# A change to a kernel

A Trainium2 kernel in raw Bass for eight cores. Each change is traced through the code before it is run; then its result is given, and at the end why.

## The inputs

From the reference program:

~~~python
kernel_name = 'mk_audio_tower_d2_tok_audfeat512_r4_4fab04'
~~~

The reference program's inputs, by name, type and shape, before any split over the cores:

~~~text
x: float32 [4, 750, 128]
L0_tok_W_z: float32 [128, 128, 2]
L0_tok_b_z: float32 [128]
L0_tok_W_f: float32 [128, 128, 2]
L0_tok_b_f: float32 [128]
L0_tok_W_o: float32 [128, 128, 2]
L0_tok_b_o: float32 [128]
L0_attn_Wqk: float32 [128, 256]
L0_attn_bqk: float32 [256]
L0_attn_Wv: float32 [128, 128]
L0_attn_bv: float32 [128]
L0_attn_Wo: float32 [128, 128]
L0_attn_bo: float32 [128]
L0_attn_rotations: float32 [8, 4, 16]
L0_ffn_router_w: float32 [128, 4]
L0_ffn_router_b: float32 [4]
L0_ffn_enc_w1: float32 [4, 128, 256]
L0_ffn_enc_b1: float32 [4, 256]
L0_ffn_enc_w2: float32 [4, 256, 256]
L0_ffn_enc_b2: float32 [4, 256]
L0_ffn_enc_g: float32 [4, 256]
L0_ffn_enc_beta: float32 [4, 256]
L0_ffn_attn_in_w: float32 [4, 256, 768]
L0_ffn_attn_in_b: float32 [4, 768]
L0_ffn_attn_out_w: float32 [4, 256, 256]
L0_ffn_attn_out_b: float32 [4, 256]
L0_ffn_lstm_wi_f: float32 [4, 256, 1024]
L0_ffn_lstm_wh_f: float32 [4, 256, 1024]
L0_ffn_lstm_b_f: float32 [4, 1024]
L0_ffn_lstm_wi_b: float32 [4, 256, 1024]
L0_ffn_lstm_wh_b: float32 [4, 256, 1024]
L0_ffn_lstm_b_b: float32 [4, 1024]
L0_ffn_sig_w1: float32 [4, 512, 256]
L0_ffn_sig_b1: float32 [4, 256]
L0_ffn_sig_w2: float32 [4, 256, 256]
L0_ffn_sig_b2: float32 [4, 256]
L0_ffn_tan_w1: float32 [4, 512, 256]
L0_ffn_tan_b1: float32 [4, 256]
L0_ffn_tan_w2: float32 [4, 256, 256]
L0_ffn_tan_b2: float32 [4, 256]
L0_ffn_dec_w1: float32 [4, 256, 256]
L0_ffn_dec_b1: float32 [4, 256]
L0_ffn_dec_w2: float32 [4, 256, 128]
L0_ffn_dec_b2: float32 [4, 128]
L0_ffn_dec_g: float32 [4, 128]
L0_ffn_dec_beta: float32 [4, 128]
L1_attn_W_Q: float32 [128, 128]
L1_attn_W_K: float32 [128, 128]
L1_attn_W_V: float32 [128, 128]
L1_ffn_pos_w: float32 [128, 1, 3]
L1_ffn_pos_b: float32 [128]
L1_ffn_qkv_w: float32 [384, 128]
L1_ffn_qkv_b: float32 [384]
L1_ffn_wo_w: float32 [128, 128]
L1_ffn_wo_b: float32 [128]
~~~

## The kernel

This version passes the check below. Parts that the changes do not touch are left out, as marked.

~~~python
from contextlib import ExitStack
import concourse.bass as bass
from concourse import mybir
ALU = mybir.AluOpType
ACT = mybir.ActivationFunctionType
F32 = mybir.dt.float32
F16 = mybir.dt.float16
BF16 = mybir.dt.bfloat16
AX = mybir.AxisListType.X
P = 128
B, T, E = 1, 749, 4
D_EXPERT = 2 * P
BANK = 512
# ... lines 14 to 39 left out
GATE_COLS = 8
# ... lines 41 to 46 left out
def start_from_one(nc, sems):
    for s in sems:
        for each in s if isinstance(s, list) else (s,):
            for one in each if isinstance(each, list) else (each,):
                nc.gpsimd.sem_inc(one, 1)
# ... lines 52 to 621 left out
def stage_lstm_inputs(nc, o_in, sum_in, w_o, w_i, cols, xw, wh, w_mv, half_scale, w_inv):
# ... lines 623 to 625 left out
    with ExitStack() as ctx:
# ... lines 627 to 638 left out
        x_sb = sb("x", [P, 2, 2, XW, GATE_COLS])
# ... lines 640 to 654 left out
        peak_done, most_done, scale_step, scaled, hi_done, lo_done = (
            sem(n) for n in ("peak_done", "most_done", "scale_step", "scaled", "hi_done", "lo_done"))
# ... lines 657 to 662 left out
        def parts(n):
            d, e = divmod(n, E)
            pairs = w_mv[:, d, e].rearrange("p k j w x -> p (k j) w x")
            return raw[:, n % RAW].rearrange("p (y x) -> p y x", x=GATE_COLS * 32), pairs[:, :, 0], pairs[:, :, 1]
# ... lines 667 to 743 left out
        def _(pool):
            def load(n):
                if n >= RAW:
                    pool.wait_ge(lo_done, n - RAW + 1)
# ... lines 748 to 758 left out
        def _(act):
            act.wait_ge(twice_done, 1)
            for i in range(trips):
# ... lines 762 to 771 left out
                for e in range(E):
                    for n in range(16):
# ... lines 774 to 778 left out
                        if n == 12 and 2 <= job < N + 2:
                            act.wait_ge(scaled, 3 * (job - 1))
                            whole, high, _ = parts(job - 2)
                            nc.scalar.activation(high, whole, ACT.Copy).then_inc(hi_done, 1)
        @block.vector
        def _(dve):
# ... lines 785 to 790 left out
            def scales(n):
# ... lines 792 to 804 left out
                gates = raw[:, n % RAW].rearrange("p (x m c) -> p x m c", m=GATE_COLS, c=32)
                for (m0, m1), doubled in (((0, G_GATE), 1.0), ((G_GATE, O_GATE), 2.0), ((O_GATE, GATE_COLS), 1.0)):
                    nc.vector.tensor_scalar(gates[:, :, m0:m1], gates[:, :, m0:m1], inv, doubled, ALU.mult, ALU.mult).then_inc(scaled, 1)
            def low_parts(n):
                src, hi, lo = parts(n)
                dve.wait_ge(hi_done, n + 1)
                dve.wait_ge(scaled, 3 * n + 3)
                nc.vector.tensor_tensor(lo, src, hi, ALU.subtract).then_inc(lo_done, 1)
# ... lines 813 to 830 left out
            dve.wait_ge(lo_done, N)
# ... lines 832 to 1728 left out
                copy_sums(2 * Q_TILES - 1)
def stage_lstm(nc, w_mv, half_scale, xw, hist):
    SLOT = 16
    PARTS_IN = 2
    WIN = 3 * SLOT
    D = 2
    STARTS = [0] + list(range(8, T, LOAD))
    CHUNK_OF = [(lo, min(hi, T)) for lo, hi in zip(STARTS, STARTS[1:] + [T])]
    N_CHUNKS = len(CHUNK_OF)
    GROUPS = (tuple((0, e) for e in range(3)), tuple((1, e) for e in range(3)), ((0, 3), (1, 3)))
    A, B_, C = range(3)
    N = [len(chains) for chains in GROUPS]
    with ExitStack() as ctx:
        sems = []
        ctx.callback(end_stage, nc, sems)
        def sem(n):
            sems.append(nc.alloc_semaphore(f"lstm_{n}"))
            return sems[-1]
        def each_group(n, shape, dt=F32):
            return [ctx.enter_context(nc.sbuf_tensor(f"lstm_{n}{g}", shape(size), dt)) for g, size in enumerate(N)]
        xw_sb = ctx.enter_context(nc.sbuf_tensor("lstm_xw", [P, 2, D, E, LOAD, GATE_COLS], F32))
        h_st = each_group("h_st", lambda n: [P, n * (2 * WIN + 1) + SLOT], F16)
        zt = each_group("zt", lambda n: [P, 2, GATE_COLS, (PARTS_IN + 1) * SLOT])
        z_sb = each_group("z", lambda n: [P, GATE_COLS * n])
        gates = each_group("gates", lambda n: [P, GATE_COLS * n])
        o_sb = each_group("o", lambda n: [P, 2 * n])
        o_scale = each_group("o_scale", lambda n: [P, 2 * n])
        o_scaled = each_group("o_scaled", lambda n: [P, 2 * n])
        prod = each_group("prod", lambda n: [P, 4 * n])
        tc_sb = each_group("tc", lambda n: [P, 2 * n])
        z_ps = [ctx.enter_context(nc.psum_tensor(f"lstm_z_ps{g}", [P, BANK], F32)) for g in range(len(N))]
        zeroed, scale_kept = sem("zeroed"), sem("scale_kept")
        xw_loaded = [[sem(f"xw_loaded{d}_{k}") for k in range(2)] for d in range(D)]
        xw_put, z_ready, turned, z_done, o_turned, zo_done, tanh_done, o_done, prod_done, c_done, h_factors = (
            [sem(f"{n}{g}") for g in range(len(N))]
            for n in ("xw_put", "z_ready", "turned", "z_done", "o_turned", "zo_done", "tanh_done", "o_done", "prod_done",
                      "c_done", "h_factors"))
        hi_done, now_done, lo_done = ([sem(f"{n}{g}") for g in range(len(N))] for n in ("hi_done", "now_done", "lo_done"))
        block = ctx.enter_context(nc.Block())
        def window(c, k):
            return (2 * c + k) * WIN + c
        def lo_then_hi(g, c, k):
            at = window(c, k) - c
            return h_st[g][:, at:at + 2 * SLOT]
        def hi_alone(g, c, k):
            at = window(c, k) - c + SLOT
            return h_st[g][:, at:at + 2 * SLOT]
        def columns(g, part):
            shifted = h_st[g][:, 0:N[g] * (2 * WIN + 1)].rearrange("p (c x) -> p c x", c=N[g])
            return shifted[:, :, 0:2 * WIN].rearrange("p c (k y) -> p k c y", k=2)[:, :, :, part * SLOT]
        by_chain = lambda x, g: x.rearrange("p (k c) -> p k c", c=N[g])
        def time(d, j):
            return j if d == 0 else T - 1 - j
        def factors(g):
            return by_chain(o_scaled[g][:], g), by_chain(tc_sb[g][:], g)
        def chunk(j):
            return next(n for n, (_, b) in enumerate(CHUNK_OF) if j < b)
        def over_chains(g, one):
            first, second = one(*GROUPS[g][0]), one(*GROUPS[g][1])
            rows, inner = first.ap[0], [list(pair) for pair in first.ap[1:]]
            return bass.AP(first.tensor, first.offset, [list(rows)] + inner + [[second.offset - first.offset, N[g]]])
        def now(g, j):
            return over_chains(g, lambda d, e: hist[:, d, :, time(d, j)].rearrange("p (k e) -> p k e", e=E)[:, :, e])
        def term(g, j):
            i = chunk(j)
            a, b = CHUNK_OF[i]
            return over_chains(g, lambda d, e: xw_sb[:, i % 2, d, e, j - a if d == 0 else b - 1 - j])
        @block.sync
        def _(sp):
            for i, (a, b) in enumerate(CHUNK_OF):
                for d in range(D):
                    if i >= 2:
                        sp.wait_ge(xw_put[d], CHUNK_OF[i - 2][1])
                        sp.wait_ge(xw_put[C], CHUNK_OF[i - 2][1])
                    first = a if d == 0 else T - b
                    sp.dma_start(xw_sb[:, i % 2, d, :, 0:b - a], xw[d].rearrange("e p t g -> p e t g")[:, :, first:first + b - a]
                                 ).then_inc(xw_loaded[d][i % 2], 16)
        @block.tensor
        def _(pe):
            pe.wait_ge(zeroed, 2 * len(N))
# ... lines 1809 to 1827 stand in the diff
            def put(g, j):
                i = chunk(j)
                if j == CHUNK_OF[i][0]:
                    for d in sorted({d for d, _ in GROUPS[g]}):
                        pool.wait_ge(xw_loaded[d][i % 2], 16 * (i // 2 + 1))
                nc.gpsimd.tensor_copy(zt[g][:, j % 2, :, PARTS_IN * SLOT:PARTS_IN * SLOT + N[g]], term(g, j)).then_inc(xw_put[g], 1)
            def out_factor(g, j):
                pool.wait_ge(o_done[g], j + 1)
                nc.gpsimd.tensor_tensor(o_scaled[g][:], o_sb[g][:], o_scale[g][:], ALU.mult).then_inc(h_factors[g], 1)
            def keep(g, j):
                o, tc = factors(g)
                pool.wait_ge(h_factors[g], 2 * j + 2)
                nc.gpsimd.tensor_tensor(now(g, j), o, tc, ALU.mult).then_inc(now_done[g], 1)
            def low(g, j):
                pool.wait_ge(hi_done[g], 1)
                nc.gpsimd.sem_inc(hi_done[g], -1)
                pool.wait_ge(now_done[g], j + 1)
                nc.gpsimd.tensor_tensor(columns(g, 0), now(g, j), columns(g, 1), ALU.subtract).then_inc(lo_done[g], 1)
            for j in range(2):
                for g in range(len(N)):
                    put(g, j)
            for j in range(T):
                if j:
                    keep(C, j - 1)
                    low(C, j - 1)
                out_factor(A, j)
                if j and j + 1 < T:
                    put(C, j + 1)
                keep(A, j)
                low(A, j)
                if j + 2 < T:
                    put(A, j + 2)
                out_factor(B_, j)
                keep(B_, j)
                low(B_, j)
                if j + 2 < T:
                    put(B_, j + 2)
                out_factor(C, j)
            keep(C, T - 1)
            for g in range(len(N)):
                pool.wait_ge(now_done[g], T)
        @block.scalar
        def _(act):
            def gate_tanh(g, j):
                act.wait_ge(z_done[g], j + 1)
                nc.scalar.activation(gates[g][:, 0:O_GATE * N[g]], z_sb[g][:, 0:O_GATE * N[g]], ACT.Tanh, scale=0.5).then_inc(tanh_done[g], 1)
            def out_gate(g, j):
                act.wait_ge(zo_done[g], j + 1)
                nc.scalar.activation(o_sb[g][:], z_sb[g][:, O_GATE * N[g]:], ACT.Sigmoid).then_inc(o_done[g], 1)
            def cell_tanh(g, j):
                act.wait_ge(c_done[g], j + 1)
                nc.scalar.activation(tc_sb[g][:], gates[g][:, O_GATE * N[g]:], ACT.Tanh, scale=0.5).then_inc(h_factors[g], 1)
            for j in range(T):
                if j:
                    cell_tanh(C, j - 1)
                for g in (A, B_):
                    gate_tanh(g, j)
                    out_gate(g, j)
                    cell_tanh(g, j)
                gate_tanh(C, j)
                out_gate(C, j)
            cell_tanh(C, T - 1)
        @block.vector
        def _(dve):
            def turn(g, j, m0, m1):
                return nc.vector.transpose(zt[g][:, j % 2, m0:m1, 0:PARTS_IN * SLOT], z_ps[g][:, m0 * 32:m1 * 32])
            def total(g, j, m0, m1):
                terms = zt[g][:, j % 2, m0:m1].rearrange("p m (x n) -> p m n x", n=SLOT)[:, :, 0:N[g]]
                return nc.vector.tensor_reduce(z_sb[g][:, m0 * N[g]:m1 * N[g]].rearrange("p (m c) -> p m c", c=N[g]), terms, AX, ALU.add)
            def gate_turn(g, j):
                dve.wait_ge(z_ready[g], j + 1)
                turn(g, j, 0, O_GATE).then_inc(turned[g], 1)
            def gate_total(g, j):
                dve.wait_ge(turned[g], j + 1)
                total(g, j, 0, O_GATE).then_inc(z_done[g], 1)
            def out_turn(g, j):
                if j + 1 < T:
                    dve.wait_ge(xw_put[g], j + 2)
                turn(g, j, O_GATE, GATE_COLS).then_inc(o_turned[g], 1)
            def out_total(g, j):
                dve.wait_ge(o_turned[g], j + 1)
                total(g, j, O_GATE, GATE_COLS).then_inc(zo_done[g], 1)
            def products(g, j):
                dve.wait_ge(tanh_done[g], j + 1)
                nc.vector.scalar_tensor_tensor(prod[g][:], gates[g][:, 0:4 * N[g]], 1.0, gates[g][:, 4 * N[g]:8 * N[g]], ALU.add, ALU.mult
                                               ).then_inc(prod_done[g], 1)
            def cell(g, j):
                dve.wait_ge(prod_done[g], j + 1)
                nc.vector.scalar_tensor_tensor(gates[g][:, 6 * N[g]:8 * N[g]], prod[g][:, 2 * N[g]:4 * N[g]], 0.5, prod[g][:, 0:2 * N[g]],
                                               ALU.mult, ALU.add).then_inc(c_done[g], 1)
            def high(g, j):
                o, tc = factors(g)
                dve.wait_ge(h_factors[g], 2 * j + 2)
                nc.vector.tensor_tensor(columns(g, 1), o, tc, ALU.mult).then_inc(hi_done[g], 2 if j + 1 < T else 1)
            for g, chains in enumerate(GROUPS):
                nc.vector.memset(h_st[g][:], 0.0).then_inc(zeroed, 1)
                nc.vector.memset(gates[g][:], 0.0).then_inc(zeroed, 1)
                for c, (d, e) in enumerate(chains):
                    nc.vector.tensor_scalar(by_chain(o_scale[g][:], g)[:, :, c], half_scale[:, d].rearrange("p (k e) -> p k e", e=E)[:, :, e],
                                            2.0, None, ALU.mult).then_inc(scale_kept, 1)
# ... lines 1928 to 1934 stand in the diff
            for j in range(T):
                gate_turn(A, j)
                gate_total(A, j)
# ... lines 1938 to 1943 stand in the diff
                gate_turn(B_, j)
                high(A, j)
                gate_total(B_, j)
                out_turn(B_, j)
                out_total(B_, j)
                products(B_, j)
                gate_turn(C, j)
                cell(B_, j)
                gate_total(C, j)
                out_turn(C, j)
                high(B_, j)
                products(C, j)
                out_total(C, j)
                cell(C, j)
            high(C, T - 1)
def audio_tower(nc, a, out):
    def scratch(name, shape, dt=F32):
        return nc.dram_tensor(f"scratch_{name}", list(shape), dt, kind="Internal").ap()
    def attention(name, src, w, cols, v_bias, experts, heads, scale, own=None):
        units = experts * B * heads // QUAD
        queries = T if own is None else TH
        q = scratch(f"{name}_q", (units, 3, QUAD * HD, queries), BF16)
        k = scratch(f"{name}_k", (units, 3, QUAD * HD, T), BF16)
        v = scratch(f"{name}_v", (units, T, P))
        o = scratch(f"{name}_o", (units, QUAD * HD, queries))
        sums = scratch(f"{name}_sums", (units, QUAD * HD, queries))
        with ExitStack() as kept:
            early = EarlyUnits(nc, kept, name, q, k, v, units) if own is None else None
            stage_qkv(nc, f"{name}p", src, w, cols, v_bias, q, k, v, experts, heads, scale, own, early)
            if own is not None:
                stage_topk_attention(nc, name, q, k, v, o, sums, a["ident"], units)
            else:
                stage_softmax_attention(nc, name, o, sums, units, early)
        return o, sums
    h0, h1, h2, h3 = (scratch(f"h{n}", (P, B, T)) for n in range(4))
    n0, n1, n2, n3 = (scratch(f"n{n}", (P, B, T)) for n in range(4))
    h_own, n_own = scratch("h_own", (P, TH)), scratch("n_own", (P, TH))
    as_source = lambda n: n.rearrange("(e k p) b t -> e k p b t", e=1, k=1)
    by_batch = lambda pair: [o.rearrange("(b g) r t -> b (g r) t", b=B) for o in pair]
    by_expert = lambda pair: [o.rearrange("(e b g) r t -> e b (g r) t", e=E, b=B) for o in pair]
    stage_tok(nc, a["x"], a["w_tok"], a["b_tok"], h0)
    stage_norm(nc, "norm0", h0, n0)
    o0 = attention("att0", as_source(n0), a["w_qkv0"], a["cols_qkv0"], a["bv0"], 1, 8, 1.0 / 4.0)
    stage_norm(nc, "norm1", h0, n1, *by_batch(o0), a["wo0"], a["cols_o0"], h1)
    enc = scratch("enc", (E, 2, P, B, T))
    stage_encode(nc, n1, a["enc_w1"], a["enc_w2"], a["cols_enc"], enc)
    oe = attention("atte", enc, a["attn_in_w"], a["cols_qkve"], a["bve"], E, 16, 1.0 / 4.0)
    xw = scratch("xw", (2, E, P, T, GATE_COLS))
    recurrent = ExitStack()
    with recurrent:
        keep = lambda name, shape, dt=F32: recurrent.enter_context(nc.sbuf_tensor(f"lstm_{name}", shape, dt))
        w_mv = keep("w_mv", [P, 2, E, 2, 4, 2, GATE_COLS * 32], F16)
        half_scale, w_inv = keep("half_scale", [P, 2, 2 * E]), keep("w_inv", [P, 2 * E])
        stage_lstm_inputs(nc, *by_expert(oe), a["attn_out_w"], (a["wi_f"], a["wi_b"]), a["cols_xw"], xw, a["wh"], w_mv, half_scale, w_inv)
        hist = keep("hist", [P, 2, 2 * E, T])
        stage_lstm(nc, w_mv, half_scale, xw, hist)
        spare = w_mv[:].rearrange("p d e k j w x -> p (d e k j w x)").bitcast(F32)
        stage_decode(nc, hist, spare, w_inv, n1, h1, a["sig_w1"], a["sig_w2"], a["tan_w1"], a["tan_w2"], a["dec_w1"], a["dec_w2"],
                     a["router_w"], a["cols_dec"], h2)
    stage_norm(nc, "norm2", h2, n2)
    stage_retention(nc, n2, h2, a["w_q1"], a["w_k1"], a["w_v1"], a["decay"], h3)
    stage_norm(nc, "norm3", h3, n3, cols=a["cols_o1"], conv=True, pick=a["pick"], n_half=n_own, h_half=h_own)
    o1 = attention("att1", as_source(n3), a["w_qkv1"], a["cols_qkv1"], a["bv1"], 1, 8, float(P) ** -0.5, own=n_own)
    stage_norm(nc, "norm4", h_own.rearrange("p (b t) -> p b t", b=B), None, *by_batch(o1), a["wo1"], a["cols_o1"], out)
def kernel(**inputs):
    import numpy as np
    import concourse.bacc as bacc
    from concourse.bass_utils import run_bass_kernel_spmd as run
    g = {k: np.asarray(v) for k, v in inputs.items()}
    ffn = lambda n: g["L0_ffn_" + n]
    columns = lambda v: v.reshape(-1, P).T
    ecolumns = lambda v: v.reshape(E, -1, P).transpose(0, 2, 1)
    zero = np.zeros((P, 1), np.float32)
    tiles = lambda w: w.reshape(E, 2, P, GATE_COLS, 4, 32).transpose(0, 2, 1, 4, 3, 5).reshape(E, P, -1)
    off = P * (TILES - 1)
    distance = np.abs(np.arange(P)[:, None] - np.arange(off + T)[None] + off)
    decay = (0.96875 ** distance).astype(np.float32)
    taps = ("L0_tok_W_z", "L0_tok_W_f", "L0_tok_W_o")
    arrays = {
        "w_tok": np.stack([g[n].transpose(1, 2, 0) for n in taps], axis=1),
# ... lines 2024 to 2067 left out
~~~

## The check

Each version is built for the chip and then run in the instruction-level simulator with its race detector on. The run must end, and the outputs must be finite and agree with the reference within bounds. A version can fail by a data race, a semaphore race, a deadlock, NaN or inf, wrong values, a read of memory that it has not written, or a refusal by the build. The simulator fills memory that was never written with NaN and refuses most reads of bytes that still belong to an earlier tile. The race detector takes semaphore waits and drains, with what follows from them, as order. Queue order serves between TensorE's matmuls and transposes, except in the row-tile case below; on another engine it does not order a compute instruction's write after an earlier compute instruction's read, whatever the distance. It also counts as data races, when nothing orders them, two engines on one PSUM bank and 32-partition quadrant, reads included; two matmuls from different row tiles of one tiling mode into one bank and quadrant; and two Pool instructions in which different Q7 cores both read or both write the same 16 partitions, the cores being counted from each operand's start partition. A wait on an engine's compute instruction covers its earlier compute instructions. Most reads of SBUF or PSUM bytes last written under another tensor's name are refused, padding included.

## Change 1, to the kernel above

~~~diff
--- before.py
+++ after.py
@@ -1809,19 +1809,21 @@
             with nc.tensor.Fori(0, T):
                 for g, chains in enumerate(GROUPS):
                     pe.wait_ge(hi_done[g], 1)
-                    nc.tensor.sem_inc(hi_done[g], -1)
                     for c, (d, e) in enumerate(chains):
                         for k in range(2):
                             for tile in range(4):
-                                nc.tensor.matmul(z_ps[g][32 * tile:32 * tile + 32, 0:GATE_COLS * 32], hi_alone(g, c, k),
-                                                 w_mv[:, d, e, k, tile, 1], start=(c == 0 and k == 0), stop=False)
+                                mm = nc.tensor.matmul(z_ps[g][32 * tile:32 * tile + 32, 0:GATE_COLS * 32], hi_alone(g, c, k),
+                                                      w_mv[:, d, e, k, tile, 1], start=(c == 0 and k == 0), stop=False)
+                                if (c, k, tile) == (0, 0, 0):
+                                    mm.then_inc(hi_done[g], -1)
                     pe.wait_ge(lo_done[g], 1)
-                    nc.tensor.sem_inc(lo_done[g], -1)
                     for c, (d, e) in enumerate(chains):
                         for k in range(2):
                             for tile in range(4):
                                 mm = nc.tensor.matmul(z_ps[g][32 * tile:32 * tile + 32, 0:GATE_COLS * 32], lo_then_hi(g, c, k),
                                                       w_mv[:, d, e, k, tile, 0], start=False, stop=(c == N[g] - 1 and k == 1))
+                                if (c, k, tile) == (0, 0, 0):
+                                    mm.then_inc(lo_done[g], -1)
                     mm.then_inc(z_ready[g], 1)
         @block.gpsimd
         def _(pool):
@@ -1928,7 +1930,8 @@
             dve.wait_ge(scale_kept, 2 * E)
             dve.wait_ge(zeroed, 2 * len(N))
             for g in range(len(N)):
-                nc.vector.sem_inc(hi_done[g], 1)
+                if g != C:
+                    nc.vector.sem_inc(hi_done[g], 1)
                 nc.vector.sem_inc(lo_done[g], 1)
             for g in range(len(N)):
                 dve.wait_ge(xw_put[g], 1)
@@ -1938,6 +1941,8 @@
                 out_turn(A, j)
                 if j:
                     high(C, j - 1)
+                else:
+                    nc.vector.sem_inc(hi_done[C], 1)
                 out_total(A, j)
                 products(A, j)
                 cell(A, j)
~~~

### Trace

1. The hunks, in order.
 - PE loop, high half: removes `nc.tensor.sem_inc(hi_done[g], -1)` and attaches `then_inc(hi_done[g], -1)` to the matmul with `(c, k, tile) == (0, 0, 0)`.
 - PE loop, low half: the same move for `lo_done[g]`. Banks, operands and the start and stop flags are the same.
 - DVE prologue: the first token of `hi_done[C]` is no longer given there; `lo_done` is still given for all three groups.
 - DVE loop: at j = 0, `nc.vector.sem_inc(hi_done[C], 1)` runs after `out_turn(A, 0)`, in the branch where `high(C, j - 1)` runs at later j.

2. What the move changes in time. The old decrement was executed by the PE sequencer right after its wait. The new one fires when the matmul completes. The PSUM page of the Trainium skill says that updates attached to an engine instruction fire on completion, and that the sequencer waits only for dispatch. PE can therefore run on to a later wait while an old token still stands. Question: can a wait on `hi_done[g]` or `lo_done[g]` see the token of the previous trip?

3. `hi_done[A]`, trips 0 and 1. The prologue sets it to 1. In trip 0 PE waits, issues 24 high matmuls and then 24 low ones, the last raising `z_ready[A]`. It goes through B, then waits on `hi_done[C]`. That token now comes only after `gate_turn(A, 0)`, whose line is `dve.wait_ge(z_ready[g], j + 1)`, here `z_ready[A]` >= 1. `z_ready[A]` is raised by the last matmul of A, and matmuls complete in program order, so both decrements of A have landed by then. Trip 1's `pe.wait_ge(hi_done[A], 1)` follows the C wait on the same sequencer. The value is 0 until `high(A, 0)` adds 2. With the old prologue token for C, nothing printed would have made this order, so the moved increment is what supplies it.

4. `hi_done[A]`, a middle trip, j = 300. PE's wait on `hi_done[C]` in trip 300 is met by `high(C, 299)`, which DVE issues in its own trip 300 after `gate_turn(A, 300)`, hence after `z_ready[A]` >= 301. So A's decrements of trip 300 precede PE's wait for A in trip 301. The last trip, 748, has no following A wait. This closes for A.

5. `hi_done[B]`. Trip j + 1 waits on A first, and that token is `high(A, j)`. In the DVE loop `gate_turn(B_, j)` stands directly before `high(A, j)` and waits for `z_ready[B]` >= j + 1. B's decrement of trip j is therefore seen before the B wait of trip j + 1. At j = 0 the same lines serve.

6. `hi_done[C]`. The wait of trip j + 1 follows the B wait, met by `high(B_, j)`. Before it DVE runs `gate_turn(C, j)`, which waits for `z_ready[C]` >= j + 1. C has 16 high and 16 low matmuls, and the last raises it. This is ordered too. The three arguments lean on one another in a ring: the C wait proves A finished, the A wait proves B, the B wait proves C. The ring starts soundly at trip 0 because every semaphore there holds only its first token and that of `hi_done[C]` comes only after `gate_turn(A, 0)`.

7. `lo_done[g]`. The low wait of trip j + 1 comes after the high wait of the same group, met by `high(g, j)`. That instruction waits for `h_factors[g]` >= 2j + 2, which needs `cell_tanh(g, j)`, `c_done`, `z_done` and so `z_ready[g]` >= j + 1. The low decrement of trip j came before that. Only `low(g, j)` can meet the new wait.

8. The Pool consumer. `high(g, j)` adds 2: one for PE, one for `low(g, j)`. Could PE's slower decrement let Pool take PE's token for the next step? `low(g, j + 1)` comes after `keep(g, j + 1)`, whose `pool.wait_ge(h_factors[g], 2 * j + 2)`, with j + 1 for j, reads 2j + 4. That needs `z_ready[g]` >= j + 2, so PE's decrement for that token is complete. Could PE take Pool's? PE's high wait of trip j + 2 comes after its low wait of trip j + 1, met by `low(g, j)`, which follows Pool's own `sem_inc(hi_done[g], -1)`. Within one step the two consumers see 2 or 1 whichever decrement comes first, and both waits ask for 1, so neither blocks and neither is early.

9. Does DVE add to a semaphore that still holds a token? `high(g, j)` follows `z_ready[g]` >= j + 1, so PE's token is gone; Pool's token of step j - 1 went before `low(g, j - 1)`, which PE waited for before `z_ready[g]` reached j + 1. The value is 0 and becomes 2.

10. Deadlock at the new increment. Before it, DVE needs `z_ready[A]` >= 1, `turned[A]` >= 1 and `xw_put[A]` >= 2. PE's A work needs `zeroed` = 6 and the A tokens, all given before. `put(A, 1)` is in Pool's opening loop, which waits only on `xw_loaded`. Nothing on this way needs C's matmuls. B runs meanwhile on its own first tokens. `gate_turn(C, 0)` stands later on DVE than the increment, and `out_factor(C, 0)` and `gate_tanh(C, 0)` simply come later. No cycle forms.

11. Is the bare `sem_inc` a weak signal? It fires when the DVE sequencer reaches it and says nothing of `out_turn(A, 0)` having finished. What PE needs from it is only the earlier wait on `z_ready[A]`, which the sequencer had passed. The z_ps[A] reads of trip 0 are kept from trip 1's matmuls by `high(A, 0)`, an engine instruction later on DVE; a wait on it covers the transposes. C's first matmuls write a bank not yet read, and read `h_st[C]`, covered by `pe.wait_ge(zeroed, 2 * len(N))`.

12. Counts at the end. `high(g, 748)` adds 1; Pool takes it for A and B, and C keeps 1. Each token is given and taken as often as before, so `end_stage`, whose body is left out, meets the same values.

13. Legality. `then_inc` of 2 on DVE is in the code, and -1 through `sem_inc` is too. A negative step attached to a matmul is new, and the Trainium skill does not say whether it is allowed. No printed line refuses it. The tagged matmul is never the last one, so it does not also carry `z_ready`.

14. Weighing. No stale token, lost token or cycle was found. The riskiest new access is PE's trip-1 wait on `hi_done[A]` against the late decrement of trip 0, closed by the DVE increment of `hi_done[C]` behind `dve.wait_ge(z_ready[g], j + 1)`. What remains is a builder that refuses the negative attached step, or a detector that objects to the late decrement beside Pool's wait. The forecast is a pass.

Verdict before the run: it passes the check (chance of passing: 75 in 100).

### Result

The version passed the check. It also gave the right result on a Trainium2 chip.

## Why change 1 passed

A near version failed with a semaphore race:

~~~text
SemaphoreRace: PE (I-10833) waits for semaphore $139 lstm_hi_done0 >= 1 but is not ordered after PE (I-10834) (decremented it to 0), which can make it false again: on hardware the wait may pass before that, after it, or never.
~~~

From that version to this one:

~~~diff
--- before.py
+++ after.py
@@ -1931,5 +1931,6 @@
             dve.wait_ge(zeroed, 2 * len(N))
             for g in range(len(N)):
-                nc.vector.sem_inc(hi_done[g], 1)
+                if g != C:
+                    nc.vector.sem_inc(hi_done[g], 1)
                 nc.vector.sem_inc(lo_done[g], 1)
             for g in range(len(N)):
@@ -1941,4 +1942,6 @@
                 if j:
                     high(C, j - 1)
+                else:
+                    nc.vector.sem_inc(hi_done[C], 1)
                 out_total(A, j)
                 products(A, j)
~~~

The weakest place is PE's own `pe.wait_ge(hi_done[g], 1)` for A in trip 1. The decrement of trip 0 is now `mm.then_inc(hi_done[g], -1)`, which fires when that matmul completes, while the PSUM page says the sequencer waits only for earlier instructions to be dispatched. The later wait could therefore pass on the old token.

The near version gives `hi_done[C]` its first token in the prologue, so PE runs through A, B and C of trip 0 with nothing proving A's first matmul complete. Its message says this of PE alone: the wait on `lstm_hi_done0` (I-10833) is not ordered after the decrement to 0 (I-10834). The name is group A's, since index 0 is A.

In this version `nc.vector.sem_inc(hi_done[C], 1)` stands in the `else:` after `gate_turn(A, 0)`, whose `dve.wait_ge(z_ready[g], j + 1)` needs A's last matmul of trip 0. PE must take that token before it reaches A in trip 1. Later trips have the same order from `high(C, j - 1)`, and `gate_turn(B_, j)` and `gate_turn(C, j)` do it for B and C. The rule comes from the message and the skill page; the order comes from the code.

The trace in hindsight. The forecast was right, and for the right cause. Step 3 decided it: it found that "nothing printed would have made this order" under the old prologue token, which is what the near version's message reports for `lstm_hi_done0`. Recounted: A has 3 × 2 × 4 = 24 matmuls per half and C has 16; `zeroed` reaches 6; `hi_done[C]` gains 1 + 748 × 2 + 1 = 1498 and loses 749 + 748, so it keeps 1.

The result settles step 13's doubt for this build: a step of -1 attached to a matmul is accepted, and it gave the right result on the chip. It also settles step 14's doubt about the detector and Pool's wait. Step 12 left the body of `end_stage` unseen, and said so.

To carry over. When a semaphore decrement moves from the sequencer to an instruction's completion, check that each later wait on that semaphore that the decrement can make false, on the same engine too, follows a signal that proves the decrement landed; check the first trip separately, where prologue tokens can bypass the loop's signal.
